# A change to a kernel

A Trainium2 kernel in raw Bass. Each change is traced through the code before it is run; then its result is given, and at the end why.

## The inputs

From the reference program:

~~~python
kernel_name = 'mk_recurrent_d1_jaxref_r8_23be85'
~~~

The reference program's inputs, by name, type and shape:

~~~text
L0_attn_hidden_states: float32 [2, 1024, 512]
L0_attn_w_qkv: float32 [1536, 512]
L0_attn_q_ln_w: float32 [512]
L0_attn_q_ln_b: float32 [512]
L0_attn_k_ln_w: float32 [512]
L0_attn_k_ln_b: float32 [512]
L0_attn_w_out: float32 [512, 512]
L0_ffn_lora_A: float32 [8, 16, 512]
L0_ffn_lora_B: float32 [8, 512, 16]
L0_ffn_W: float32 [512, 512]
L0_ffn_bias: float32 [512]
L0_ffn_lora_weights: float32 [8]
~~~

## The kernel

This version passes the check below. Parts that the changes do not touch are left out, as marked.

~~~python
from contextlib import ExitStack
import concourse.bass as bass
from concourse import mybir
F32 = mybir.dt.float32
F32R = mybir.dt.float32r
BF16 = mybir.dt.bfloat16
ALU = mybir.AluOpType
ACT = mybir.ActivationFunctionType
AX = mybir.AxisListType
P = 128
B, S, D = 2, 1024, 512
H = 32
HD = D // H
DC = D // P
TILES = B * S // P
GT = 4
GROUPS = TILES // GT
SB = S // P
CLIP = 8.0
LN_EPS = 1e-5
NR, LR = 8, 16
LORA_SCALE = 32 / LR
QH = 4
QUADS = B * H // QH
BUFS = 3
PARTS = 3
N_ALIBI = 4 * PARTS
HALF = 64
TERMS = [(0, 0), (0, 1), (1, 0)]
R_DOT = N_ALIBI
R_MAX = R_DOT + len(TERMS) * HD
K_MAX = R_MAX
R_LOW = R_MAX + 2
K_EXP = R_LOW + 1
CW = 512
MASKED = -1e30
TB = 4
assert K_EXP <= HALF
UNITS = [(1, kb) for kb in (0, 7, 1, 6, 2, 5, 3, 4)] + [(0, kb) for kb in (0, 3, 1, 2)]
NU, NU1 = 12, 8
NPROB = 4
LAG = 2
def unit_cols(u):
    c, kb = UNITS[u]
    q0 = max(CW * c, P * kb)
    return q0, CW * (c + 1) - q0
def is_diag(u):
    c, kb = UNITS[u]
    return kb >= 4 * c
def unit_pairs(u):
    return 2 if unit_cols(u)[1] > CW // 2 else 1
DIAG1 = sum(is_diag(u) for u in range(NU1))
DIAG = sum(is_diag(u) for u in range(NU))
def diag_before(u):
    return sum(is_diag(x) for x in range(u))
MAX = [[(0, 0, 0), (0, 4, 1), (1, 0, 0), (1, 4, 1)], [(0, 1, 0), (1, 1, 0)],
# ... lines 57 to 60 left out
def piece_cols(qb, kc):
    return min(CW, P * (qb + 1) - CW * kc)
HEAD = 4
TURN_R, NRED = 18, NMAX + 1
FIRST, LAST = QUADS, 0
def slot_at(r):
    i = HEAD + r - (r > TURN_R)
    return 1 + i // NMAX, i % NMAX
def slot_of_end(end):
    return next(r for r in range(NRED) if r != TURN_R and slot_at(r)[1] == end)
def has_slot(left, r):
    return r == TURN_R or slot_at(r)[0] <= left or left == LAST and r in WO_SLOTS
def has_unit(left, u):
    return left < FIRST if u < NU1 else left >= 1
def spread():
    out, done, cols = [], 0, [unit_cols(u)[1] for u in range(NU)]
    for u in range(NU):
        at = [sum(cols[:u]) + cols[u] * (j + 1) / 2 for j in range(2)]
        for a in at:
            upto = round(NRED * a / sum(cols))
            out.append(range(done, upto))
            done = upto
    return out
SPREAD = spread()
assert SPREAD[-1].stop == NRED
def after_slot(r):
    return min(NU - 1, next((u for u in range(1, NU) if SPREAD[2 * u - 1].stop > r), NU - 1))
ROWS_U = [after_slot(slot_of_end(end) + 2) for end in (END0, END1)]
ROWS_Q = [slot_at(slot_of_end(end))[0] for end in (END0, END1)]
assert ROWS_U[0] != ROWS_U[1]
HEAD_ROWS = int(HEAD > END0)
U_TAKE1 = NU1 - 1 + LAG
U_TAKE0 = LAG - 1
WO_SLOTS = (0, 1)
RING = 7
# ... lines 96 to 115 left out
EXP_AT, ROWS_AT, RED_AT, OWNER, FULL_E = places()
PLACES = -(-len(OWNER) // RING) * RING
FULL_X = FULL_E - 2
def has_rows(left, c):
    return ROWS_Q[c] <= left
def has_place(left, at):
    if at not in OWNER:
        return False
    kind, number = OWNER[at]
    if kind == "red":
        return has_slot(left, number // 2)
    if at in ROWS_AT.values():
        return has_rows(left, 0 if ROWS_AT[0] == at else 1)
    return has_unit(left, max(u for (u, j), first in EXP_AT.items() if first <= at))
def count(left, kind, at=PLACES):
    return sum(OWNER[x][0] == kind for x in range(at) if has_place(left, x))
def exp_base(n, left):
    if left == FIRST:
        return HEAD_ROWS
    if left == LAST:
        return HEAD_ROWS + count(FIRST, "exp") + (QUADS - 2) * FULL_E + count(1, "exp") + FULL_E - count(2, "exp")
    return n * FULL_E + HEAD_ROWS + count(FIRST, "exp")
def red_base(n, left):
    if left == FIRST:
        return HEAD
    if left == LAST:
        return HEAD + (QUADS - 1) * NRED + count(1, "red") // 2
    return (n + 1) * NRED + HEAD
def unit_base(n, left):
    if left == FIRST:
        return 0
    return n * (FULL_X // 2) + sum(unit_pairs(u) for u in range(NU1, NU))
def pairs_before(left, u):
    return sum(unit_pairs(x) for x in range(u) if has_unit(left, x))
assert count(BUFS, "exp") == FULL_E == count(2, "exp") and count(2, "red") == 2 * NRED
assert all(has_place(FIRST, at) for at in range(PLACES - 2 * RING, PLACES) if at in OWNER)
def build(nc, x_in, w_qkv, q_w, q_b, k_w, k_b, w_out, lora_a, lora_b, ffn_w, ffn_bias, lora_w, alibi, out):
    with ExitStack() as ctx:
        sem = lambda name: ctx.enter_context(nc.semaphore(name))
        sb = lambda name, shape, dt: ctx.enter_context(nc.sbuf_tensor(name, shape, dt))
        scratch = {(t, part): nc.dram_tensor(f"{t}{part + 1}_scratch", [B, D, S], F32R, kind="Internal").ap()
                   for t in "qk" for part in range(2)}
        alibi_r = nc.dram_tensor("alibi_scratch", [2, H, N_ALIBI, S], F32R, kind="Internal").ap()
        psum = ctx.enter_context(nc.psum_tensor("psum", [P, 8, 512], F32))
        bank = [psum[:, i, :] for i in range(8)]
        v_all = sb("v_all", [P, QUADS, SB, QH * HD], F32)
        z_all = sb("z_all", [P, TILES, D], F32)
        ident = sb("ident", [P, P], F32)
        mask_q = [sb(f"mask_q{i}", [P, 2 * P], BF16) for i in range(2)]
# ... lines 165 to 169 left out
        turner = Turner(nc, sem, sb, [bank[6], bank[7]], ident, scratch)
        quad_in = QuadLoads(sem, scratch, alibi, alibi_r, ones, low)
        project_stage(nc, sem, bank, turner, quad_in, v_all, z_all, ident, mask_q, mask_k, qT0, kT0, ones,
                      x_in, w_qkv, q_w, q_b, k_w, k_b, lora_a, lora_b, ffn_w, ffn_bias, lora_w)
        attn = v_all
# ... lines 175 to 177 left out
        def stage(pool, n, i, t):
            pool.tensor_copy(at[t % 2].rearrange("p (m f) -> p m f", f=QH * HD),
                             av[:, bass.ds((i >> 1) % B, 1), :, bass.ds((i % 2) * TB + t, 1), :]
                             .rearrange("p a m k f -> p (a m k) f")).then_inc(staged, 1)
        qT = [qT0] + [sb(f"qT{i}", [P, 2, S], F32R) for i in range(1, BUFS)]
        kT = [kT0] + [sb(f"kT{i}", [P, 2, S], F32R) for i in range(1, BUFS)]
        assert (QUADS - 1) % BUFS == 0
        wo_hi = kT[1][:, :, :].rearrange("p a (b d) -> p (a b) d", d=D)
        wo_lo = qT[1][:, :, :].rearrange("p a (b d) -> p (a b) d", d=D)
        attend_stage(nc, sem, bank, turner, quad_in, qT, kT, v_all, ident, mask_q, mask_k, attn, w_out, wo_hi, wo_lo, stage)
        combine_stage(nc, sem, bank, x_in, wo_hi, wo_lo, z_all, at, staged, stage, ident, out)
class Turner:
    UP = 4
    FULL0, LO0, STORE0 = 4, 2, 32
    def __init__(self, nc, sem, sb, qk_bank, ident, scratch):
        self.nc, self.qk_bank, self.ident, self.scratch = nc, qk_bank, ident, scratch
        self.qk = [sb(f"qk{i}", [P, 2, 2, D], F32) for i in range(2)]
        self.full = [sb(f"full{i}", [P, 2, 2 * P], F32) for i in range(2)]
        self.part = [[sb(f"part{x + 1}_{i}", [P, 2, 2 * P], F32R) for i in range(2)] for x in range(2)]
        self.ln = sb("ln", [P, 4, DC], F32)
        self.qk_norm = sem("qk_norm")
        self.qk_turned = sem("qk_turned")
        self.qk_full = sem("qk_full")
        self.qk_hi = sem("qk_hi")
        self.qk_lo = sem("qk_lo")
        self.qk_store = [sem(f"qk_stored{i}") for i in range(2)]
    def tensor(self, pe, n, par, k, pair):
        pe.wait_ge(self.qk_norm, (n >> 2) * 2 + 2)
        pe.wait_ge(self.qk_full, 2 * n - 2 + self.FULL0)
        for x in range(2):
            c = 2 * (k % 2) + x
            for t in range(2):
                mm = pe.transpose(self.qk_bank[par][:, (2 * x + t) * P:(2 * x + t + 1) * P],
                                  self.qk[pair][:, k // 2, t, c * P:(c + 1) * P], self.ident[:, :])
        mm.then_inc(self.qk_turned, 1)
    def scalar(self, act, n, par, k, pair):
        i = k // 2
        act.wait_ge(self.qk_turned, n + 1)
        act.wait_ge(self.qk_lo, n - 1 + self.LO0)
        act.wait_ge(self.qk_store[par], (n >> 1) * 32 + self.STORE0)
        for x in range(2):
            c = 2 * (k % 2) + x
            act.activation(self.full[par][:, x, :], self.qk_bank[par][:, x * 2 * P:(x + 1) * 2 * P], ACT.Identity,
                           bias=self.ln[:, 2 * i + 1, c:c + 1], scale=self.ln[:, 2 * i, c:c + 1]).then_inc(self.qk_full, 1)
        act.wait_ge(self.qk_full, 2 * n + 2 + self.FULL0)
        act.activation(self.part[0][par][:, :, :], self.full[par][:, :, :], ACT.Copy).then_inc(self.qk_hi, 1)
    def gpsimd(self, pool, n, par, k, pair):
        pool.wait_ge(self.qk_hi, n + 1)
        pool.tensor_tensor(self.part[1][par][:, :, :], self.full[par][:, :, :], self.part[0][par][:, :, :].bitcast(F32),
                           ALU.subtract).then_inc(self.qk_lo, 1)
    def sync(self, sp, n, par, k, pair):
        t, c0 = "qk"[k // 2], 2 * (k % 2)
        row, tok = (n >> 4) % B, (n >> 2) % 4
        for x, (ready, start) in enumerate(((self.qk_hi, 0), (self.qk_lo, self.LO0))):
            sp.wait_ge(ready, n + 1 + start)
            dst = self.scratch[t, x][bass.ds(row, 1), c0 * P:(c0 + 2) * P, bass.ds(tok * 2 * P, 2 * P)].bitcast(F32)
            sp.dma_start(dst.rearrange("a (c p) t -> p (a c) t", p=P), self.part[x][par][:, :, :].bitcast(F32))\
              .then_inc(self.qk_store[par], 16)
    def last_pair(self, k):
        return (TILES // 2 - 1) * self.UP + k, k % 2, k, 1
    def stored(self, sp, tiles):
        for par in range(2):
            sp.wait_ge(self.qk_store[par], tiles * 32 + self.STORE0)
class QuadLoads:
    SEM = 16 * 2 * 2 * (len(TERMS) + 1)
    def __init__(self, sem, scratch, alibi, alibi_r, ones, low):
        self.scratch, self.alibi, self.alibi_r, self.ones, self.low = scratch, alibi.bitcast(BF16), alibi_r, ones, low
        self.loaded = [sem(f"qk_loaded{i}") for i in range(BUFS)]
        self.ones_in = sem("ones_in")
        self.ones_set = sem("ones_set")
        self.alibi_in = sem("alibi_in")
    def convert_alibi(self, pool):
        pool.dma_start(self.alibi_r.rearrange("t h r s -> (t h r) s"), self.alibi.rearrange("t h r s -> (t h r) s"))\
            .then_inc(self.alibi_in, 16)
    def load(self, sp, n, s, q, k):
        for tile, t in ((k, 1), (q, 0)):
            for g in range(2):
                r0 = HALF * g
                rows = self.alibi_r[t].bitcast(F32).rearrange("(m p g) r s -> g m r p s", p=2, g=2)[g]
                sp.dma_start(tile[r0:r0 + N_ALIBI, :, :].bitcast(F32), rows[bass.ds(n % (H // QH), 1)]
                             .rearrange("a r p s -> (a r) p s")).then_inc(self.loaded[s], 16)
                for j, term in enumerate(TERMS):
                    src = self.scratch["qk"[t], term[t]].bitcast(F32).rearrange("b (m p g d) s -> g (b m) d p s", p=2, g=2, d=HD)[g]
                    r1 = r0 + R_DOT + HD * j
                    sp.dma_start(tile[r1:r1 + HD, :, :].bitcast(F32), src[bass.ds(n, 1)].rearrange("a d p s -> (a d) p s"))\
                      .then_inc(self.loaded[s], 16)
    def low_rows(self, pool):
        for t in range(2):
            for b in range(SB):
                value = -2.0 ** (6 + 112 - 32 * b) if t == 0 else 2.0 ** (32 * b - 112)
                pool.memset(self.low[t][:, b * P + t * HALF:b * P + (t + 1) * HALF], value).then_inc(self.ones_set, 1)
                pool.memset(self.low[t][:, b * P + (1 - t) * HALF:b * P + (2 - t) * HALF], 0.0).then_inc(self.ones_set, 1)
    ROWS_SET = 1 + 4 * SB
    ROWS_IN = 16 * 2 * 3
    def load_rows(self, sp, q, k):
        for g in range(2):
            r0 = HALF * g + R_MAX
            sp.dma_start(k[r0:r0 + 2, :, :].bitcast(F32).rearrange("r p (a t) -> r (p a) t", t=P),
                         self.ones[:, :].unsqueeze(1).broadcast_to([2, 2 * SB, P])).then_inc(self.ones_in, 16)
            for tile, t in ((q, 0), (k, 1)):
                r1 = HALF * g + R_LOW
                sp.dma_start(tile[r1:r1 + 1, :, :].bitcast(F32), self.low[t][:, :].unsqueeze(1).broadcast_to([1, 2, S]))\
                    .then_inc(self.ones_in, 16)
def project_stage(nc, sem, bank, turner, quad_in, v_all, z_all, ident, mask_q, mask_k, qT0, kT0, ones,
                  x_in, w_qkv, q_w, q_b, k_w, k_b, lora_a, lora_b, ffn_w, ffn_bias, lora_w):
    WG = 4
    with ExitStack() as ctx:
        sb = lambda name, shape, dt: ctx.enter_context(nc.sbuf_tensor(name, shape, dt))
        wt_hi = sb("wt_hi", [P, DC, WG * D], F32R)
        wt_lo = sb("wt_lo", [P, DC, WG * D], F32R)
        w_raw = [z_all[:, 2 * GT:3 * GT, :], z_all[:, 3 * GT:4 * GT, :]]
        w_raw += [turner.qk[i][:, :, :, :].rearrange("p a b d -> p (a b) d") for i in range(2)]
        xt = sb("xt", [P, GT, D], F32)
        xT_hi = [sb(f"xT_hi{i}", [P, DC, P], F32R) for i in range(2)]
        xT_lo = [sb(f"xT_lo{i}", [P, DC, P], F32R) for i in range(2)]
        ln_rows = sb("ln_rows", [4 * DC, P], F32)
        qk, qk_norm = turner.qk, turner.qk_norm
        bias_bc = sb("bias_bc", [P, D], F32)
        la, lbt = z_all[:, GT, :], z_all[:, GT + 1, :]
        lb = z_all[:, GT + 2, :].rearrange("p (t r) -> p t r", t=DC)
        lwb = sb("lwb", [P, NR], F32)
        eps = sb("eps", [P, 1], F32)
        st = sb("st", [P, 3, 6], F32)
        mv = sb("mv", [P, 3, 2], F32)
        sd = sb("sd", [P, 3], F32)
        rs = sb("rs", [P, 3], F32)
        consts = sem("consts")
        x_in_sem = [sem(f"x_loaded{i}") for i in range(GT)]
        w_in_sem = [sem(f"w_loaded{i}") for i in range(WG)]
        lora_in = sem("lora_loaded")
        small_in = sem("small_loaded")
# ... lines 309 to 338 left out
        UP = turner.UP
        LORA, SMALL = 16 * (1 + DC + 1), 16 * 5
        PREP = len(prep_bank)
        vt = v_all[:, :, :, :].rearrange("p (b m) k f -> p b m k f", b=B)
        def groups(eng, body):
            body(0, True, False)
            with eng.Fori(1, GROUPS - 1) as g:
                body(g, False, False)
            body(GROUPS - 1, False, True)
        def units(g, t, first, unit):
            if not (first and t < 2):
                for x in range(2):
                    k = 2 * (t % 2) + x
                    unit((g * 2 + t // 2 - 1) * UP + k, k % 2, k, 1 - t // 2)
        with nc.Block() as block:
            @block.sync
            def _(sp):
                def load_w(g):
                    sp.dma_start(w_raw[g], w_src[g].rearrange("(t p) d -> p t d", p=P)).then_inc(w_in_sem[g], 16)
                def load_x(t):
                    sp.dma_start(xt[:, t, :], xr[t]).then_inc(x_in_sem[t], 16)
# ... lines 360 to 375 left out
                def body(g, first, last):
                    for t in range(GT):
                        if not last:
                            sp.wait_ge(x_turned, g * GT + t + 1)
                            sp.dma_start(xt[:, t, :], xr[bass.ds(g * GT + GT + t, 1)].rearrange("a p d -> (a p) d")).then_inc(x_in_sem[t], 16)
                        units(g, t, first, lambda *unit: turner.sync(sp, *unit))
                        if last and t == 1:
                            turner.stored(sp, SB)
                            sp.wait_ge(quad_in.alibi_in, 16)
                            quad_in.load(sp, 0, 0, qT0, kT0)
                            sp.wait_ge(quad_in.ones_set, quad_in.ROWS_SET)
                            quad_in.load_rows(sp, qT0, kT0)
                groups(sp, body)
            @block.gpsimd
            def _(pool):
# ... lines 391 to 396 left out
                def put(m, row, at, fill):
                    pool.affine_select(out=m, in_=m, compare_op=ALU.not_equal, fill=fill, base=-at,
                                       pattern=[[1, m.shape[1]]], channel_multiplier=-row).then_inc(consts, 1)
# ... lines 400 to 408 left out
                quad_in.convert_alibi(pool)
                pool.memset(ones[:, :], 1.0).then_inc(quad_in.ones_set, 1)
                quad_in.low_rows(pool)
                pool.sem_inc(turner.qk_lo, turner.LO0)
                for i in range(2):
                    pool.sem_inc(turner.qk_store[i], turner.STORE0)
                def body(g, first, last):
                    for t in range(GT):
                        units(g, t, first, lambda *unit: turner.gpsimd(pool, *unit))
# ... lines 418 to 421 left out
                def weights_hi(g):
                    for n in range(g * DC, (g + 1) * DC):
                        act.wait_ge(w_turned, n + 1)
                        act.activation(wt_hi[:, n % DC, g * D:(g + 1) * D], prep_bank[n % PREP][:, :], ACT.Copy).then_inc(w_hi_done, 1)
                def x_deviation(n):
                    act.wait_ge(x_stat, n + 1)
                    act.activation(sd[:, 2:3], mv[:, 2, 1:2], ACT.Sqrt, bias=eps[:, 0:1]).then_inc(x_sd, 1)
                def x_split(n, par):
                    act.wait_ge(x_turned, n + 1)
                    act.activation(xT_hi[par][:, :, :], turn_bank[par][:, :].rearrange("p (c t) -> p c t", c=DC),
                                   ACT.Copy).then_inc(x_hi, 1)
# ... lines 433 to 441 left out
                def body(g, first, last):
                    for t in range(GT):
                        n = g * GT + t
                        nxt = not (last and t == GT - 1)
                        if nxt:
                            x_deviation(n + 1)
                        units(g, t, first, lambda *unit: turner.scalar(act, *unit))
                        act.wait_ge(qk_stat, n + 1)
                        act.activation(sd[:, 0:2], mv[:, 0:2, 1], ACT.Sqrt, bias=eps[:, 0:1]).then_inc(qk_sd, 1)
                        if nxt:
                            x_split(n + 1, (t + 1) % 2)
# ... lines 453 to 473 left out
                def turn_x(n, t):
                    pe.wait_ge(x_norm, n + 1)
                    for c in range(DC):
                        mm = pe.transpose(turn_bank[t % 2][:, c * P:(c + 1) * P], xt[:, t, c * P:(c + 1) * P], ident[:, :])
                    mm.then_inc(x_turned, 1)
                def project(n, t, which, signal):
                    wcols = slice(which * D, (which + 1) * D)
                    terms = [(xT_hi, wt_hi), (xT_hi, wt_lo), (xT_lo, wt_hi)]
                    for j, (a, w) in enumerate(terms):
                        for c in range(DC):
                            mm = pe.matmul(out_bank[which], a[t % 2][:, c, :], w[:, c, wcols],
                                           start=(j == 0 and c == 0), stop=(j == 2 and c == DC - 1))
                    mm.then_inc(signal, 1)
# ... lines 487 to 524 left out
            def _(v):
# ... lines 526 to 528 left out
                CHAIN = 5
                chained = [0]
                def chain(ins, base):
                    chained[0] += 1
                    ins.then_inc(dve, 1)
                    v.wait_ge(dve, base + chained[0])
                def stats(slot, src, base):
                    chain(v.bn_stats(st[:, slot, :], src), base)
                    v.sem_inc(waited, 1)
                    return v.bn_aggr(mv[:, slot, :], st[:, slot, :])
                def x_stats(t, k, base):
                    v.wait_ge(x_in_sem[t], 16 * k)
                    stats(2, xt[:, t, :], base).then_inc(x_stat, 1)
                def x_normalise(n, t, base):
                    v.wait_ge(x_sd, n + 1)
                    chain(v.reciprocal(rs[:, 2:3], sd[:, 2:3]), base)
                    v.tensor_scalar(xt[:, t, :], xt[:, t, :], mv[:, 2, 0:1], rs[:, 2:3], ALU.subtract, ALU.mult).then_inc(x_norm, 1)
                def x_split(n, par):
                    v.wait_ge(x_hi, n + 1)
                    v.tensor_tensor(xT_lo[par][:, :, :], turn_bank[par][:, :].rearrange("p (c t) -> p c t", c=DC),
                                    xT_hi[par][:, :, :].bitcast(F32), ALU.subtract).then_inc(x_lo, 1)
                def weights_lo(g):
                    for n in range(g * DC, (g + 1) * DC):
                        v.wait_ge(w_hi_done, n + 1)
                        v.tensor_tensor(wt_lo[:, n % DC, g * D:(g + 1) * D], prep_bank[n % PREP][:, :],
                                        wt_hi[:, n % DC, g * D:(g + 1) * D].bitcast(F32), ALU.subtract).then_inc(w_lo_done, 1)
# ... lines 555 to 563 left out
                v.wait_ge(lb_turned, 1)
                v.tensor_scalar(lbt[:, :], turn_bank[1][:, :], LORA_SCALE, None, ALU.mult).then_inc(lbt_ready, 1)
                weights_lo(2)
                x_split(0, 0)
                weights_lo(3)
                v.wait_ge(ln_turned, 1)
                for i, scale in enumerate((HD ** -0.5, 1.0)):
                    ins = v.tensor_scalar(turner.ln[:, 2 * i:2 * i + 2, :],
                                          turn_bank[1][:, 2 * i * DC:2 * (i + 1) * DC].rearrange("p (a c) -> p a c", c=DC),
                                          scale, None, ALU.mult)
                ins.then_inc(ln_scaled, 1)
                v.wait_ge(small_in, SMALL)
                before = chained[0]
                def body(g, first, last):
                    for t in range(GT):
                        n = g * GT + t
                        nxt = not (last and t == GT - 1)
                        base = n * CHAIN + before
                        pair = qk[t // 2]
# ... lines 583 to 595 left out
                        half = g >> 1
                        dst = vt[:, bass.ds(half, 1), :, bass.ds((g % 2) * GT + t, 1), :].rearrange("p a m k f -> p (a m k) f")
                        v.tensor_scalar(dst, out_bank[2].rearrange("p (m f) -> p m f", f=QH * HD), -CLIP, CLIP,
                                        ALU.max, ALU.min).then_inc(v_done, 1)
                        if nxt:
# ... lines 601 to 607 left out
                        v.wait_ge(z_out, n + 1)
                        v.tensor_tensor(z_all[:, bass.ds(n, 1), :].rearrange("p a d -> p (a d)"), out_bank[3], bias_bc[:, :],
                                        ALU.add).then_inc(z_done, 1)
                groups(v, body)
def attend_stage(nc, sem, bank, turner, quad_in, qT, kT, v_all, ident, mask_q, mask_k, attn, w_out, wo_hi, wo_lo, stage):
    with ExitStack() as ctx:
        sb = lambda name, shape, dt: ctx.enter_context(nc.sbuf_tensor(name, shape, dt))
        vq = [sb(f"vq{i}", [P, SB, QH, 32], F32) for i in range(BUFS)]
        prob = [sb(f"prob{i}", [P, QH, CW], F32) for i in range(NPROB)]
        oT = [sb(f"oT{i}", [P, CW], F32) for i in range(2)]
        top = sb("top", [P, 2, 2, SB + 4], F32)
        mcol = [sb(f"mcol{i}", [P, 2, 2, 2, 4], F32R) for i in range(2)]
        mrow = [sb(f"mrow{i}", [32, P], F32) for i in range(2)]
        inv = sb("inv", [P, 2 * 4, QH], F32)
        warm = sb("warm", [P, 1], F32)
        wo_raw = turner.qk[0][:, :, :, :].rearrange("p a b d -> p (a b) d")
        ring, out_t = bank[0:RING], bank[RING]
        loaded, LOADS = quad_in.loaded, quad_in.SEM
        v_filled = sem("v_filled")
        v_copied = sem("v_copied")
        red_out = [sem(f"red_out{g}") for g in range(2)]
        red_done = sem("red_done")
        m_chain = sem("m_chain")
        m_cols = [sem(f"m_cols{c}") for c in range(2)]
        m_in = [sem(f"m_in{c}") for c in range(2)]
        rows_out = sem("rows_out")
        exp_out = [sem(f"exp_out{g}") for g in range(2)]
        exp_done = sem("exp_done")
        unit_seen = sem("unit_seen")
        masked = sem("masked")
        pv_done = sem("pv_done")
        o_taken = sem("o_taken")
        inv_done = sem("inv_done")
        wo_in = sem("wo_loaded")
        wo_hi_done = sem("wo_hi_done")
        ROWS_SEM = 16 * 4
        ROWS0, PV0 = 64, 16
        turn_after = {0: 0, 1: 1, 2: 2, 3: 3}
        HRING = RING - 1
        def steps(eng, step):
            step(-1, BUFS - 1, -1, FIRST)
            with eng.Fori(0, QUADS // BUFS - 1) as i:
                for s in range(BUFS):
                    step(i * BUFS + s, s, i, BUFS)
            for n in range(QUADS - QUADS % BUFS - BUFS, QUADS):
                step(n, n % BUFS, n // BUFS, QUADS - 1 - n)
        def unit_number(n, left, u):
            return u - NU1 if left == FIRST else n * NU + (NU - NU1) + u
        def masked_number(n, left, u):
            return diag_before(u) - DIAG1 if left == FIRST else n * DIAG + (DIAG - DIAG1) + diag_before(u)
        def exp_number(n, left, at):
            return exp_base(n, left) + count(left, "exp", at)
        with nc.Block() as block:
            @block.sync
            def _(sp):
                def send_rows(s, c):
                    for g in range(2):
                        for p in range(2):
                            r = HALF * g + R_MAX
                            j = 16 * g + 8 * p
                            sp.dma_start(qT[s][r:r + 2, p, c * CW:(c + 1) * CW].bitcast(F32).rearrange("x (b t) -> x b t", t=P),
                                         mrow[c][j:j + 8, :]).then_inc(m_in[c], 16)
                for k in range(2):
                    turner.sync(sp, *turner.last_pair(k))
                for s in range(1, BUFS):
                    quad_in.load_rows(sp, qT[s], kT[s])
                quad_in.load(sp, 1, 1, qT[1], kT[1])
                for k in range(2, turner.UP):
                    turner.sync(sp, *turner.last_pair(k))
                if HEAD_ROWS:
                    sp.wait_ge(exp_done, 1)
                    send_rows(0, 0)
                quad_in.load(sp, 2, 2, qT[2], kT[2])
                turner.stored(sp, TILES)
                sp.dma_start(wo_raw[:, :, :], w_out.rearrange("(t p) d -> p t d", p=P)).then_inc(wo_in, 16)
                def step(n, s, i, left):
                    for c in sorted(range(2), key=lambda c: ROWS_U[c]):
                        if has_rows(left, c):
                            sp.wait_ge(exp_done, exp_number(n, left, ROWS_AT[c]) + 1)
                            send_rows((s + ROWS_Q[c]) % BUFS, c)
                    if BUFS <= left < FIRST:
                        sp.wait_ge(exp_done, exp_number(n, left, EXP_AT[NU1 - 1, unit_pairs(NU1 - 1) - 1]) + 2)
                        quad_in.load(sp, n + BUFS, s, qT[s], kT[s])
                steps(sp, step)
                sp.wait_ge(m_in[0], ROWS_SEM * QUADS + ROWS0)
                sp.wait_ge(m_in[1], ROWS_SEM * QUADS + ROWS0)
            @block.gpsimd
            def _(pool):
                for c in range(2):
                    pool.sem_inc(m_in[c], ROWS0)
                for k in range(2):
                    turner.gpsimd(pool, *turner.last_pair(k))
                for i in range(BUFS):
                    pool.memset(vq[i][:, :, :, :], 1.0).then_inc(v_filled, 1)
                pool.wait_ge(v_filled, BUFS)
                def copy_v(n, s):
                    pool.tensor_copy(vq[s][:, :, :, 0:HD], v_all[:, bass.ds(n, 1), :, :]
                                     .rearrange("p a k (h d) -> p (a k) h d", h=QH)).then_inc(v_copied, 1)
                for k in range(2, turner.UP):
                    turner.gpsimd(pool, *turner.last_pair(k))
                def step(n, s, i, left):
                    if left >= 1:
                        if left < FIRST:
                            pool.wait_ge(pv_done, unit_number(n - 2, 0, NU1) + PV0)
                        copy_v(n + 1, (s + 1) % BUFS)
                    for u in range(NU):
                        if has_unit(left, u) and is_diag(u):
                            pool.wait_ge(exp_done, exp_number(n, left, EXP_AT[u, unit_pairs(u) - 1]) + 2)
                            pool.sem_inc(unit_seen, 1)
                            pool.affine_select(out=prob[u % NPROB][:, :, 0:P], in_=prob[u % NPROB][:, :, 0:P], compare_op=ALU.is_ge,
                                               fill=0.0, base=0, pattern=[[0, QH], [1, P]], channel_multiplier=-1).then_inc(masked, 1)
                    if left == LAST:
                        pool.wait_ge(red_done, 2 * red_base(n, left) + count(left, "red"))
                        stage(pool, 0, 0, 0)
                steps(pool, step)
            @block.scalar
            def _(act):
                def copy_rows(c, number, src):
                    act.wait_ge(rows_out, number + 1)
                    act.activation(mrow[c][:, :], src[0:32, 0:P], ACT.Copy).then_inc(exp_done, 1)
                for k in range(turner.UP):
                    turner.scalar(act, *turner.last_pair(k))
                act.activation(warm[:, :], ident[:, 0:1], ACT.Exp)
                if HEAD_ROWS:
                    copy_rows(0, 0, ring[2 * HEAD % HRING])
                def take_output(n, left, u, c):
                    act.wait_ge(pv_done, unit_number(n, left, u) + 1 + PV0)
                    act.activation(oT[c][:, :], out_t[:, :], ACT.Copy).then_inc(o_taken, 1)
                def take_weights(n, left, slots):
                    for r in slots:
                        for x in range(2):
                            if left == LAST and r in WO_SLOTS:
                                act.wait_ge(red_out[x], red_base(n, left) + r + 1)
                                act.activation(wo_hi[:, 2 * r + x, :], ring[(RED_AT[r] + x) % RING], ACT.Copy).then_inc(wo_hi_done, 1)
                def step(n, s, i, left):
                    for u in range(NU):
                        for c in range(2):
                            if u == ROWS_U[c] and has_rows(left, c):
                                act.wait_ge(m_in[c], (n + ROWS_Q[c]) * ROWS_SEM + ROWS0)
                                copy_rows(c, 2 * n + 2 + HEAD_ROWS + (ROWS_U[c] > ROWS_U[1 - c]), ring[ROWS_AT[c] % RING])
                        if has_unit(left, u):
                            w, np = unit_cols(u)[1], unit_pairs(u)
                            act.wait_ge(pv_done, unit_number(n, left, u) - NPROB + 1 + PV0)
                            for j in range(np):
                                if j == 1:
                                    take_weights(n, left, SPREAD[2 * u])
                                for g in range(2):
                                    src = ring[(EXP_AT[u, j] + g) % RING]
                                    act.wait_ge(exp_out[g], unit_base(n, left) + pairs_before(left, u) + j + 1)
                                    if np == 2:
                                        act.activation(prob[u % NPROB][:, 2 * j + g, 0:w], src[:, 0:w], ACT.Exp).then_inc(exp_done, 1)
                                    else:
                                        act.activation(prob[u % NPROB][:, g:QH:2, 0:w], src[:, 0:2 * w].rearrange("r (p w) -> r p w", p=2),
                                                       ACT.Exp).then_inc(exp_done, 1)
                            take_weights(n, left, SPREAD[2 * u + 1] if np == 2 else [*SPREAD[2 * u], *SPREAD[2 * u + 1]])
                        if u == U_TAKE0 and left < FIRST:
                            take_output(n, left, -1, 0)
                        if u == U_TAKE1 and left < FIRST:
                            take_output(n, left, NU1 - 1, 1)
                steps(act, step)
            @block.tensor
            def _(pe):
                pe.sem_inc(pv_done, PV0)
                def bank_free(n, left, at):
                    back, of = at - RING, left
                    while True:
                        if back < 0:
                            if of == FIRST:
                                break
                            back, of = back + PLACES, of if of == BUFS else of + 1
# ... lines 778 to 781 left out
                    before = n if of == left and back < at else n - 1
                    if of == FIRST and back < 0:
                        uses = [x for x in range(2 * HEAD + HEAD_ROWS) if x % HRING == at % RING]
                        if at % RING < HRING and uses:
# ... lines 786 to 796 left out
                def maxima_slot(s, pieces, banks, free):
                    qb, kc = pieces[0][1:]
                    w, n, diag = piece_cols(qb, kc), len(pieces), kc == qb // 4
                    def mask(j, g, dst, cols, start, stop):
                        rows = slice(HALF * g, HALF * (g + 1))
                        src = mask_k[j][rows, g, 2 * P - cols:2 * P]
                        if len(dst.shape) == 3:
                            src = src.unsqueeze(1).broadcast_to([HALF, n, cols])
                        return pe.matmul(dst, mask_q[j][rows, P * g:P * (g + 1)], src, start=start, stop=stop)
                    several = diag and n > 1
                    if several:
                        for j in range(2):
                            for g in range(2):
                                if j == 0:
                                    free(g)
                                mask(j, g, banks[g][:, 0:n * w].rearrange("r (n w) -> r n w", n=n), w, j == 0, False)
                    for x, (p, qb, kc) in enumerate(pieces):
                        for g in range(2):
# ... lines 815 to 840 left out
                def apply_v(n, s, left, u):
# ... lines 842 to 853 left out
                    mm.then_inc(pv_done, 1)
                def turn_rows(c, q, dst):
                    pe.wait_ge(m_cols[c], q + 1)
                    pe.transpose(dst[0:32, 0:P], mcol[c][:, :, :, :, :].bitcast(F32).rearrange("p g a x b -> p (g a x b)"),
                                 ident[:, :]).then_inc(rows_out, 1)
                def turn_output(n, left):
                    for c in range(2):
                        at = RED_AT[TURN_R] + c
                        bank_free(n, left, at)
                        if left == FIRST:
                            pe.transpose(ring[at % RING][:, 0:P], ident[:, :], ident[:, :]).then_inc(red_out[c], 1)
                            continue
                        pe.wait_ge(o_taken, 2 * n + 1 + c)
                        for b in range(4):
                            mm = pe.transpose(ring[at % RING][:, b * P:(b + 1) * P], oT[c][:, b * P:(b + 1) * P], ident[:, :])
                        mm.then_inc(red_out[c], 1)
                def turn_out_weights(n, left, r):
                    pe.wait_ge(wo_in, 16)
                    for x in range(2):
                        at = RED_AT[r] + x
                        bank_free(n, left, at)
                        dc = 2 * r + x
                        for t in range(4):
                            mm = pe.transpose(ring[at % RING][:, t * P:(t + 1) * P], wo_raw[:, t, dc * P:(dc + 1) * P], ident[:, :])
                        mm.then_inc(red_out[x], 1)
                pe.wait_ge(loaded[0], LOADS)
                for r in range(HEAD):
                    def head_free(g):
                        if 2 * r + g >= HRING:
                            pe.wait_ge(red_done, 2 * r + g - HRING + 1)
# ... lines 884 to 886 left out
                if HEAD_ROWS:
                    pe.wait_ge(red_done, 2 * HEAD - HRING + 1)
                    turn_rows(0, 0, ring[2 * HEAD % HRING])
                pe.wait_ge(turner.qk_full, turner.UP * TILES + turner.FULL0)
                pe.wait_ge(quad_in.ones_in, quad_in.ROWS_IN * BUFS)
                def step(n, s, i, left):
                    def slots(which):
                        for r in which:
                            if r == TURN_R:
                                turn_output(n, left)
                            elif left == LAST and r in WO_SLOTS:
                                turn_out_weights(n, left, r)
                            elif has_slot(left, r):
                                quad, k = slot_at(r)
                                if k == 0:
                                    pe.wait_ge(loaded[(s + quad) % BUFS], (i + 1 + (s + quad) // BUFS) * LOADS)
                                maxima_slot((s + quad) % BUFS, MAX[k], [ring[(RED_AT[r] + g) % RING] for g in range(2)],
                                            lambda g: bank_free(n, left, RED_AT[r] + g))
                    for u in range(NU):
                        for c in range(2):
                            if u == ROWS_U[c] and has_rows(left, c):
                                bank_free(n, left, ROWS_AT[c])
                                turn_rows(c, n + ROWS_Q[c], ring[ROWS_AT[c] % RING])
                        here = has_unit(left, u)
                        if here and u == 0:
                            pe.wait_ge(m_in[1], (n + 1) * ROWS_SEM + ROWS0)
                        if here and u == NU1:
                            pe.wait_ge(m_in[0], (n + 2) * ROWS_SEM + ROWS0)
                        quad = s if u < NU1 else (s + 1) % BUFS
                        if here:
                            exponents(n, quad, left, u, 0)
                        slots(SPREAD[2 * u])
                        if u >= LAG and has_unit(left, u - LAG):
                            if u - LAG == NU1:
                                pe.wait_ge(v_copied, n + 2)
                            apply_v(n, s if u - LAG < NU1 else (s + 1) % BUFS, left, u - LAG)
                        if u < LAG and left < FIRST:
                            apply_v(n - 1, s, left + 1 if left != BUFS else left, NU + u - LAG)
                        if here and unit_pairs(u) == 2:
                            exponents(n, quad, left, u, 1)
                        slots(SPREAD[2 * u + 1])
                steps(pe, step)
            @block.vector
            def _(v):
                def maxima(slot, banks, pieces):
                    p, qb, kc = pieces[0]
                    w, n, e = piece_cols(qb, kc), len(pieces), SB * kc + qb - 4 * kc
                    for g in range(2):
# ... lines 935 to 940 left out
                        else:
                            dst, src = top[:, g, :, 0:SB + 1:SB], src.rearrange("r (p e w) -> r p e w", p=2, e=2)
                        v.tensor_reduce(dst, src, AX.X, ALU.max).then_inc(red_done, 1)
                def split(c, chain, slots):
                    v.wait_ge(red_done, 2 * slots)
                    if c == 1:
                        v.tensor_tensor(top[:, :, :, 4:8], top[:, :, :, 4:8], top[:, :, :, 8:12], ALU.max).then_inc(m_chain, 1)
                        chain += 1
                        v.wait_ge(m_chain, chain)
                    m = top[:, :, :, 4 * c:4 * c + 4]
                    hi, lo = (mcol[c][:, :, :, x, :] for x in range(2))
                    v.tensor_scalar(hi, m, -1.0, None, ALU.mult).then_inc(m_chain, 1)
                    v.wait_ge(m_chain, chain + 1)
                    v.scalar_tensor_tensor(out=lo, in0=m, scalar=-1.0, in1=hi.bitcast(F32), op0=ALU.mult, op1=ALU.subtract)\
                     .then_inc(m_cols[c], 1)
                def normalise(n, slot, banks):
                    for c in range(2):
                        v.wait_ge(red_out[c], slot + 1)
                        o = banks[c].rearrange("p (b h x) -> p b h x", b=4, h=QH)
                        v.reciprocal(inv[:, 4 * c:4 * c + 4, :], o[:, :, :, HD]).then_inc(inv_done, 1)
                        v.wait_ge(inv_done, 2 * n + c + 1)
                        dst = attn[:, bass.ds(n, 1), 4 * c:4 * c + 4, :].rearrange("p a b (h d) -> p (a b) h d", h=QH)
                        v.tensor_tensor(dst, o[:, :, :, 0:HD], inv[:, 4 * c:4 * c + 4, :].unsqueeze(3).broadcast_to([P, 4, QH, HD]),
                                        ALU.mult).then_inc(red_done, 1)
                def reduce(slot, banks, quad, k):
                    maxima(slot, banks, MAX[k])
                    if k == END0:
                        split(0, 3 * quad, slot + 1)
                    if k == END1:
                        split(1, 3 * quad + 1, slot + 1)
                for r in range(HEAD):
                    reduce(r, [ring[(2 * r + g) % HRING] for g in range(2)], 0, r)
                def step(n, s, i, left):
                    for r in range(NRED):
                        if not has_slot(left, r):
                            continue
                        slot = red_base(n, left) + count(left, "red", RED_AT[r]) // 2
                        banks = [ring[(RED_AT[r] + g) % RING] for g in range(2)]
                        if r == TURN_R:
                            if left == FIRST:
                                for c in range(2):
                                    v.wait_ge(red_out[c], slot + 1)
                                    v.memset(inv[:, 4 * c:4 * c + 4, :], 0.0).then_inc(red_done, 1)
                            else:
                                normalise(n, slot, banks)
                        elif left == LAST:
                            for x in range(2):
                                dc = 2 * r + x
                                v.wait_ge(wo_hi_done, dc + 1)
                                v.tensor_tensor(wo_lo[:, dc, :], banks[x], wo_hi[:, dc, :].bitcast(F32), ALU.subtract).then_inc(red_done, 1)
                        else:
                            quad, k = slot_at(r)
                            reduce(slot, banks, n + quad, k)
                steps(v, step)
def combine_stage(nc, sem, bank, x_in, wo_hi, wo_lo, z_all, at, staged, stage, ident, out):
    with ExitStack() as ctx:
        sb = lambda name, shape, dt: ctx.enter_context(nc.sbuf_tensor(name, shape, dt))
# ... lines 998 to 1017 left out
        def tiles(eng, step):
            with eng.Fori(0, TILES // TB - 1) as i:
                for t in range(TB):
                    step(i * TB + t, i, t, TB)
            i = TILES // TB - 1
            for t in range(TB):
                step(i * TB + t, i, t, TB - 1 - t)
        with nc.Block() as block:
            @block.sync
            def _(sp):
                for t in range(2):
                    sp.dma_start(xc[t][:, :], xr[t]).then_inc(x_loaded[t], 16)
                def step(n, i, t, left):
                    sp.wait_ge(y_done, n + 1 + Y0)
                    sp.dma_start(yr[bass.ds(n, 1)].rearrange("a p d -> (a p) d"), y[t % 2][:, :]).then_inc(y_stored[t % 2], 16)
                    if left >= 2:
                        sp.dma_start(xc[t % 2][:, :], xr[bass.ds(n + 2, 1)].rearrange("a p d -> (a p) d")).then_inc(x_loaded[t % 2], 16)
                tiles(sp, step)
                for t in range(2):
                    sp.wait_ge(y_stored[t], 16 * TILES // 2 + 16)
            @block.gpsimd
            def _(pool):
                def step(n, i, t, left):
                    if left:
                        pool.wait_ge(a_turned, n + A0)
                        stage(pool, n + 1, i + (t + 1) // TB, (t + 1) % TB)
                tiles(pool, step)
            @block.scalar
            def _(act):
                def cut(n, t):
                    act.wait_ge(a_turned, n + 1 + A0)
                    act.activation(aT_hi[t % 2][:, :, :], turn_bank[t % 2][:, :].rearrange("p (c t) -> p c t", c=DC),
                                   ACT.Copy).then_inc(a_hi, 1)
                cut(0, 0)
                def step(n, i, t, left):
                    act.wait_ge(y_done, n - 1 + Y0)
                    act.activation(gate[t % 2][:, :], z_all[:, bass.ds(n, 1), :].rearrange("p a d -> p (a d)"),
                                   ACT.Silu).then_inc(gated, 1)
                    if left:
                        cut(n + 1, t + 1)
# ... lines 1058 to 1062 left out
                def turn_tile(n, t):
                    pe.wait_ge(staged, n + 1)
                    for c in range(DC):
                        mm = pe.transpose(turn_bank[t % 2][:, c * P:(c + 1) * P], at[t % 2][:, c * P:(c + 1) * P], ident[:, :])
                    mm.then_inc(a_turned, 1)
                turn_tile(0, 0)
                def step(n, i, t, left):
                    if left:
                        turn_tile(n + 1, t + 1)
                    pe.wait_ge(a_hi, n + 1)
                    pe.wait_ge(a_lo, n + 1)
                    pe.wait_ge(multiplied, n - 1 + MUL0)
                    for j, (a, w) in enumerate([(aT_hi, wo_hi), (aT_hi, wo_lo), (aT_lo, wo_hi)]):
                        for c in range(DC):
                            mm = pe.matmul(out_bank[t % 2][:, :], a[t % 2][:, c, :], w[:, c, :],
                                           start=(j == 0 and c == 0), stop=(j == 2 and c == DC - 1))
                    mm.then_inc(projected, 1)
# ... lines 1080 to 1086 left out
                def cut(n, t):
                    v.wait_ge(a_hi, n + 1)
                    v.tensor_tensor(aT_lo[t % 2][:, :, :], turn_bank[t % 2][:, :].rearrange("p (c t) -> p c t", c=DC),
                                    aT_hi[t % 2][:, :, :].bitcast(F32), ALU.subtract).then_inc(a_lo, 1)
                cut(0, 0)
                def step(n, i, t, left):
                    if left:
                        cut(n + 1, t + 1)
                    v.wait_ge(projected, n + 1)
                    v.wait_ge(gated, n + 1)
                    v.tensor_tensor(prod[t % 2][:, :], out_bank[t % 2][:, :], gate[t % 2][:, :], ALU.mult).then_inc(multiplied, 1)
                    v.wait_ge(multiplied, n + 1 + MUL0)
                    v.wait_ge(x_loaded[t % 2], (i * 2 + t // 2) * 16 + 16)
                    v.wait_ge(y_stored[t % 2], (i * 2 + t // 2) * 16 + 16)
                    v.tensor_tensor(y[t % 2][:, :], prod[t % 2][:, :], xc[t % 2][:, :], ALU.add).then_inc(y_done, 1)
                tiles(v, step)
_INS = ['L0_attn_hidden_states', 'L0_attn_w_qkv', 'L0_attn_q_ln_w', 'L0_attn_q_ln_b', 'L0_attn_k_ln_w', 'L0_attn_k_ln_b',
# ... lines 1104 to 1109 left out
    rows = _np.empty((2, H, N_ALIBI, S), _np.float32)
    for h in range(H):
        left = _np.float32(slopes[h])
# ... lines 1113 to 1120 left out
def kernel(**inputs):
# ... lines 1122 to 1127 left out
    for name in _INS:
        a = _np.ascontiguousarray(inputs[name])
        arrays[f"in_{name}_dram"] = a
        args.append(nc.dram_tensor(f"in_{name}_dram", a.shape, _mybir.dt.from_np(a.dtype), kind="ExternalInput").ap())
    rows = alibi_rows()
    arrays["alibi_dram"] = rows
    args.append(nc.dram_tensor("alibi_dram", rows.shape, _mybir.dt.uint16, kind="ExternalInput").ap())
    args.append(nc.dram_tensor("out_0_dram", (B, S, D), _mybir.dt.float32, kind="ExternalOutput").ap())
# ... lines 1136 to 1139 left out
~~~

## The check

Each version is built for the chip and then run in the instruction-level simulator with its race detector on. The run must end, and the outputs must be finite and agree with the reference within bounds. A version can fail by a data race, a semaphore race, a deadlock, NaN or inf, wrong values, a read of memory that it has not written, or a refusal by the build. The simulator fills memory that was never written with NaN and refuses most reads of bytes that still belong to an earlier tile.

## Change 1, to the kernel above

~~~diff
--- before.py
+++ after.py
@@ -249,11 +249,13 @@
     def convert_alibi(self, pool):
         pool.dma_start(self.alibi_r.rearrange("t h r s -> (t h r) s"), self.alibi.rearrange("t h r s -> (t h r) s"))\
             .then_inc(self.alibi_in, 16)
-    def load(self, sp, n, s, q, k):
+    def load(self, sp, n, s, q, k, by_parts=False):
         for tile, t in ((k, 1), (q, 0)):
             for g in range(2):
                 r0 = HALF * g
                 rows = self.alibi_r[t].bitcast(F32).rearrange("(m p g) r s -> g m r p s", p=2, g=2)[g]
+                if by_parts and (t, g) != (1, 0):
+                    sp.wait_ge(self.loaded[s], 16 * (len(TERMS) + 1) * (2 * (1 - t) + g))
                 sp.dma_start(tile[r0:r0 + N_ALIBI, :, :].bitcast(F32), rows[bass.ds(n % (H // QH), 1)]
                              .rearrange("a r p s -> (a r) p s")).then_inc(self.loaded[s], 16)
                 for j, term in enumerate(TERMS):
@@ -671,20 +673,22 @@
                     turner.sync(sp, *turner.last_pair(k))
                 for s in range(1, BUFS):
                     quad_in.load_rows(sp, qT[s], kT[s])
-                quad_in.load(sp, 1, 1, qT[1], kT[1])
+                quad_in.load(sp, 1, 1, qT[1], kT[1], by_parts=True)
                 for k in range(2, turner.UP):
                     turner.sync(sp, *turner.last_pair(k))
                 if HEAD_ROWS:
                     sp.wait_ge(exp_done, 1)
                     send_rows(0, 0)
-                quad_in.load(sp, 2, 2, qT[2], kT[2])
-                turner.stored(sp, TILES)
-                sp.dma_start(wo_raw[:, :, :], w_out.rearrange("(t p) d -> p t d", p=P)).then_inc(wo_in, 16)
                 def step(n, s, i, left):
                     for c in sorted(range(2), key=lambda c: ROWS_U[c]):
                         if has_rows(left, c):
                             sp.wait_ge(exp_done, exp_number(n, left, ROWS_AT[c]) + 1)
                             send_rows((s + ROWS_Q[c]) % BUFS, c)
+                    if left == FIRST:
+                        quad_in.load(sp, 2, 2, qT[2], kT[2])
+                        turner.stored(sp, TILES)
+                    if left == 1:
+                        sp.dma_start(wo_raw[:, :, :], w_out.rearrange("(t p) d -> p t d", p=P)).then_inc(wo_in, 16)
                     if BUFS <= left < FIRST:
                         sp.wait_ge(exp_done, exp_number(n, left, EXP_AT[NU1 - 1, unit_pairs(NU1 - 1) - 1]) + 2)
                         quad_in.load(sp, n + BUFS, s, qT[s], kT[s])
~~~

### Trace

1. The diff, hunk by hunk.
- `load` gains `by_parts`. When it is set, `sp` waits on `loaded[s]` before each (tile, g) part except the first.
- The quad 1 load (slot 1: `qT[1]`, `kT[1]`, `loaded[1]`) uses it.
- The quad 2 load and `turner.stored(sp, TILES)` move from before `steps` into the step with `left == FIRST`, after its row sends.
- The DMA into `wo_raw` (a view of `turner.qk[0]`) moves to the step with `left == 1`, after its row sends.

2. Part waits. The target is `16 * (len(TERMS) + 1) * (2 * (1 - t) + g)` with three terms, so 64 times the part index. The order is (1,0), (1,1), (0,0), (0,1). Index 0 has no wait, and the others wait for 64, 128 and 192. Each part issues one alibi DMA and three term DMAs of 16 each, which is 64.
Could a target be out of reach, or be met by a different mixture of increments? Before the wait for 64, exactly four DMAs on `loaded[1]` exist, so 64 means all four are complete. The same holds at 128 and 192. The Trainium skill (DMA page) warns that two DMAs sharing a semaphore can fill an intermediate count. Here each wait asks for the full sum of everything issued, so no partial mixture meets it. The total ends at 256, which is `SEM` = 16\*2\*2\*4 and what PE waits for. The next use of slot 1 is quad 4, loaded at n=1, with PE target 512. Unchanged.

3. Does blocking `sp` inside the quad 1 load starve anyone? These DMAs need no engine. Before them `sp` has issued the stores for `last_pair(0)` and `last_pair(1)`. Behind them sit the stores of k=2 and k=3. `turner.scalar` for k=3 has n = 7\*4+3 = 31 and waits for `qk_store[1]` at 15\*32+32, which is met by stores up to n=29 (k=1), already issued. For k=2, n=30 needs stores up to n=28 (k=0), also issued. So ACT and Pool finish all four pairs, and PE's wait for `qk_full` can be met. The part waits only cost time.

4. Data read by the quad 1 and 2 loads. `src[bass.ds(n, 1)]` over (b m) has 8 quads per batch, so quads 1 and 2 are batch 0. In the project stage `sp` ran `turner.stored(sp, SB)` and waited for `alibi_in` before quad 0's load, and `sp` itself issues the later loads. The batch 0 scratch has therefore landed. The last-pair stores write row (n >> 4) % B = 1, a different batch.

5. Who first needs quad 2? `steps` starts with `step(-1, 2, -1, FIRST)`. In it, `slot_at(r)` gives quad offset 1 or 2, because i reaches at most HEAD+NMAX-1. Ring slot (2+1)%3 = 0 is quad 0, and (2+2)%3 = 1 is quad 1. `exponents` there run only for u >= NU1, with `quad = (s + 1) % BUFS` = 0. So no use of slot 2 appears in the printed selections of that step. In step 0 (s=0) offset 2 reaches slot 2, where PE waits for `loaded[(s + quad) % BUFS]` at (0+1+0)\*256 = 256. The new load supplies exactly 256 at the end of `sp`'s FIRST step. The read stays guarded.

6. Is there a cycle in the FIRST step? `sp` now waits for the two row copies on `exp_done` before loading quad 2.
- HEAD_ROWS is 1 if HEAD > END0. END0 is not printed, and either value is handled by the same formulas.
- With it 1, `ROWS_Q[0]` is 2. ACT's row copy for c=0 needs `m_in[0]` at (-1+2)\*64+64 = 128, met by ROWS0 plus the earlier `send_rows(0, 0)`. With ROWS_Q of 1 it needs only 64, already given by `sem_inc`.
- PE waits there for `loaded[1]`, `ones_in` at 96\*3 and `m_in[0]` at (n+2)\*64+64 = 128, where HEAD_ROWS=1 has supplied the head send. Otherwise the FIRST send, which still precedes the moved load, supplies it.
- DVE's maxima depend on PE alone, and Pool's masks depend on `exp_done`.

None of these needs `loaded[2]` or the `stored` result, so `sp` gets through. `places` is left out, but the exp number and waits for these row sends are unchanged.

7. Row traffic against the later load. In FIRST, `send_rows` writes rows 60 and 61 (plus 64\*g) of `qT[1]` or `qT[0]`. The quad load writes r0 to r0+12 and three blocks of 16 up to r0+60, so rows 60 and above are untouched. The rows for quad 2 go into `qT[2]` rows 60 and 61, again disjoint from the load even if it is still in flight. `load_rows` writes k rows 60 and 61 and row 62 of both. Also disjoint.

8. Batch 1 loads. They start at quad 8, issued at n=5 by `quad_in.load(sp, n + BUFS, ...)`. `turner.stored(sp, TILES)` runs in FIRST on the same sequencer, before the Fori, with targets 16\*32+32 per parity. All 16 pairs per parity are issued by then. The guard on batch 1 scratch is kept. The tail covers n=12 with left 3, which loads quad 15, so no load is lost.

9. The `wo_raw` move. The tail is `range(12, 16)` with left 3, 2, 1, 0, so `left == 1` happens once, at n=14, in plain Python. It is never true in the Fori, where left is BUFS = 3. `wo_in` therefore gets exactly 16. The only printed reader is `turn_out_weights`, reached only at left == LAST, with `pe.wait_ge(wo_in, 16)`. Could PE reach that wait while `sp` still needs PE? At n=14, `sp` needs only rows with ROWS_Q <= 1, produced in step 14, before PE's step 15. No cycle.

10. Overwriting `turner.qk[0]`. The last pairs all use pair index 1, hence `qk[1]`. Readers of `qk[0]` belong to the project block, and the store wait in FIRST follows them too. The write comes later than before, so it adds no new earlier access. `wo_hi` and `wo_lo` are kT[1] and qT[1], and their writes by ACT and DVE at LAST keep their waits. The final `m_in` waits at 64\*16+64 see the same sends.

11. Weighing. No wait lacks its increments, no use of slot 2 in the printed code precedes `loaded[2]`, and scratch reads stay behind their stores. The riskiest new access is the late quad 2 load into `qT[2]`/`kT[2]`, closed by PE's `pe.wait_ge(loaded[(s + quad) % BUFS], ...)` in step 0. Second is the weight load at n=14, closed by `pe.wait_ge(wo_in, 16)`. The forecast is a pass.

Verdict before the run: it passes the check (chance of passing: 94 in 100).

### Result

The version passed the check.

## Why change 1 passed

A near version failed with a semaphore race:

~~~text
SemaphoreRace: SP (I-2652) waits for semaphore $108 qk_loaded1 >= 16, which can be met by SP (I-2648) (incremented it to 16) and also by SP (I-2650) (incremented it to 48): on hardware the wait may pass after either.
~~~

From that version to this one:

~~~diff
--- before.py
+++ after.py
@@ -250,21 +250,18 @@
         pool.dma_start(self.alibi_r.rearrange("t h r s -> (t h r) s"), self.alibi.rearrange("t h r s -> (t h r) s"))\
             .then_inc(self.alibi_in, 16)
-    def load(self, sp, n, s, q, k, under_way=None):
-        begun = 0
-        def begin(dst, src):
-            nonlocal begun
-            if under_way is not None and begun >= under_way:
-                sp.wait_ge(self.loaded[s], 16 * (begun - under_way + 1))
-            sp.dma_start(dst.bitcast(F32), src).then_inc(self.loaded[s], 16)
-            begun += 1
+    def load(self, sp, n, s, q, k, by_parts=False):
         for tile, t in ((k, 1), (q, 0)):
             for g in range(2):
                 r0 = HALF * g
                 rows = self.alibi_r[t].bitcast(F32).rearrange("(m p g) r s -> g m r p s", p=2, g=2)[g]
-                begin(tile[r0:r0 + N_ALIBI, :, :], rows[bass.ds(n % (H // QH), 1)].rearrange("a r p s -> (a r) p s"))
+                if by_parts and (t, g) != (1, 0):
+                    sp.wait_ge(self.loaded[s], 16 * (len(TERMS) + 1) * (2 * (1 - t) + g))
+                sp.dma_start(tile[r0:r0 + N_ALIBI, :, :].bitcast(F32), rows[bass.ds(n % (H // QH), 1)]
+                             .rearrange("a r p s -> (a r) p s")).then_inc(self.loaded[s], 16)
                 for j, term in enumerate(TERMS):
                     src = self.scratch["qk"[t], term[t]].bitcast(F32).rearrange("b (m p g d) s -> g (b m) d p s", p=2, g=2, d=HD)[g]
                     r1 = r0 + R_DOT + HD * j
-                    begin(tile[r1:r1 + HD, :, :], src[bass.ds(n, 1)].rearrange("a d p s -> (a d) p s"))
+                    sp.dma_start(tile[r1:r1 + HD, :, :].bitcast(F32), src[bass.ds(n, 1)].rearrange("a d p s -> (a d) p s"))\
+                      .then_inc(self.loaded[s], 16)
     def low_rows(self, pool):
         for t in range(2):
@@ -677,5 +674,5 @@
                 for s in range(1, BUFS):
                     quad_in.load_rows(sp, qT[s], kT[s])
-                quad_in.load(sp, 1, 1, qT[1], kT[1], under_way=3)
+                quad_in.load(sp, 1, 1, qT[1], kT[1], by_parts=True)
                 for k in range(2, turner.UP):
                     turner.sync(sp, *turner.last_pair(k))
~~~

The riskiest place is the set of waits added inside one quad load, because all 16 of its DMAs increment the same `loaded[1]`. `if by_parts and (t, g) != (1, 0)` puts one before each part except the first, and the target keeps them sound. Each wait asks for `16 * (len(TERMS) + 1) * (2 * (1 - t) + g)`, that is 64, 128 or 192, exactly the sum of every DMA issued on that semaphore so far. Such a value cannot be reached until all of those DMAs have completed.

The near version waited for `16 * (begun - under_way + 1)` with `under_way=3`. Its first wait was for 16 while three DMAs were in flight. The message says that I-2648 (which brought it to 16) or I-2650 (which brought it to 48) could meet the wait. The rule that decides the case is behind the message: a wait races with an increment that it did not count when that increment can meet it in place of those it counted and is ordered neither after the wait nor after the increments that the wait counted, because on hardware it may then pass after either. The Trainium skill's DMA page gives the chip's reason: completion is not FIFO, and an intermediate count on a shared semaphore does not say which data landed.

The moved loads hold too. `sp` issues the quad 2 load in its FIRST step, before its step 0, and PE waits for `loaded[(s + quad) % BUFS]` at 256 before its maxima. `wo_raw` is filled once, at n=14, and guarded by `pe.wait_ge(wo_in, 16)`. `turner.stored(sp, TILES)` still precedes every load of batch 1, which starts at n=5.

The trace in hindsight. The forecast was right. Step 2 decided it: it compared each target with the total issued and ruled out partial mixtures, which is exactly where the near version broke. Recounted: four DMAs per part, targets 64, 128, 192, end 256; last pairs n=28 to 31; tail n=12 to 15, with quad 15 loaded at n=12.

Step 6 rests partly on left-out lines (END0, `places`), but it covered both values of HEAD_ROWS, and both give the `m_in` counts stated. The pass settles the doubt about a cycle in the FIRST step for the simulated program; the chip was not run.

To carry over. When waits are added between DMAs that share one semaphore, check that each target equals the full sum of all increments issued so far, or that every increment it leaves out is ordered after those it counts; otherwise a smaller target, meant to keep a few in flight, can be met by any of them.
